# A change to a kernel

A Trainium2 kernel in raw Bass. Each change is traced through the code before it is run; then its result is given, and at the end why.

## The inputs

From the reference program:

~~~python
kernel_name = 'mk_vit_tower_d2_tok_img512_r4_8483b6'
~~~

The reference program's inputs, by name, type and shape:

~~~text
x: float32 [64, 3, 224, 224]
L0_tok_w: float32 [128, 768]
L0_tok_b: float32 [128]
L0_attn_Wq: float32 [128, 128]
L0_attn_Wk: float32 [128, 128]
L0_attn_Wv: float32 [128, 128]
L0_ffn_Wr: float32 [128, 8]
L0_ffn_W1: float32 [8, 128, 512]
L0_ffn_b1: float32 [8, 512]
L0_ffn_W2: float32 [8, 512, 128]
L0_ffn_b2: float32 [8, 128]
L1_attn_Wq: float32 [128, 128]
L1_attn_Wk: float32 [128, 128]
L1_attn_Wv: float32 [128, 128]
L1_attn_Wo: float32 [128, 128]
L1_attn_bo: float32 [128]
L1_attn_q_gamma: float32 [16]
L1_attn_q_beta: float32 [16]
L1_attn_k_gamma: float32 [16]
L1_attn_k_beta: float32 [16]
L1_ffn_Wg: float32 [128, 8]
L1_ffn_bg: float32 [8]
L1_ffn_W1: float32 [8, 128, 512]
L1_ffn_b1: float32 [8, 512]
L1_ffn_W2: float32 [8, 512, 128]
L1_ffn_b2: float32 [8, 128]
~~~

## The kernel

This version passes the check below. Parts that the changes do not touch are left out, as marked.

~~~python
from contextlib import ExitStack
import concourse.bass as bass
from concourse import mybir
ALU = mybir.AluOpType
ACT = mybir.ActivationFunctionType
F32 = mybir.dt.float32
BF16 = mybir.dt.bfloat16
X = mybir.AxisListType.X
IMAGES, CHANNELS, SIDE, PATCH = 64, 3, 224, 16
GRID = SIDE // PATCH
TOKENS = GRID * GRID
TILE = TOKENS // 2
D = 128
EXPERTS, FF = 8, 512
CHUNKS = FF // 128
ALL = IMAGES * TOKENS
UNITS = IMAGES // 2
TPU = 4
COLS = TPU * TILE
# ... lines 20 to 26 left out
def wait(eng, sem, value, apart=False):
    if isinstance(value, int) and value <= 0:
        return
    eng.wait_ge(sem, value)
    if apart and not isinstance(value, int):
        eng.sem_inc(PASSED[str(eng.engine)], 1)
# ... lines 33 to 40 left out
    def wait(self, eng):
        eng.wait_ge(self.sem, 16 * len(self.pairs))
class ExpertWeights:
    def __init__(self, sb, sem, w1, w2, b2):
        self.w1, self.w2, self.b2 = w1, w2, b2
        self.w1e = sb("w1_all", [128, EXPERTS, FF])
# ... lines 47 to 49 left out
    def load(self, sp, e):
        sp.dma_start(self.w1e[:, e, :], self.w1[e]).then_inc(self.sem, 16)
        sp.dma_start(self.w2e[:, e], self.w2[e].rearrange("(f p) d -> p f d", p=128)).then_inc(self.sem, 16)
        sp.dma_start(self.b2e[:, e, :], self.b2[e:e + 1].to_broadcast([128, D])).then_inc(self.sem, 16)
    def wait(self, eng):
        eng.wait_ge(self.sem, 48 * EXPERTS)
# ... lines 56 to 88 left out
def build(nc, x, L0_tok_w, L0_tok_b, L0_attn_Wq, L0_attn_Wk, L0_attn_Wv, L0_ffn_Wr, L0_ffn_W1, L0_ffn_b1,
# ... lines 90 to 92 left out
    with ExitStack() as ctx:
# ... lines 94 to 135 left out
        expert_w = ExpertWeights(sb, sem, L1_ffn_W1, L1_ffn_W2, L1_ffn_b2)
        second = attend_and_route(nc, sb, ps, sem, early, attn_w, wg_sb, bo_b, bg_b, gains, hd_dram, acc_dram, rows_dram,
                         ident, ident_b, ones, mask_qk, halfpow, made, groups, expert_w)
        routed = routed_experts(nc, sb, ps, sem, early, b1n_routed, expert_w, acc_dram, rows_dram, ident, groups)
# ... lines 140 to 163 left out
def embed_and_attend(nc, sb, ps, sem, early, made, groups, x, w_tok, b_tok, wq, wk, wv, wr, hd_dram, ident, ident_b, ones,
                     mask_qk, halfpow, logits_dram, xn_dram):
    with ExitStack() as ph:
        S = lambda name, shape, dt=F32: sb(name, shape, dt, ph)
        P = lambda name, shape, dt=F32: ps(name, shape, dt, ph)
# ... lines 169 to 172 left out
        w_nat = S("w_nat", [D, CHANNELS * PATCH * PATCH])
# ... lines 174 to 234 left out
        def load_weights(sp):
            sp.dma_start(w_nat[:], w_tok).then_inc(w_loaded, 16)
# ... lines 237 to 240 left out
        with nc.Block() as block:
# ... lines 242 to 258 left out
            def _(dve):
                st = Steps(dve, w_prep, 20, 0)
                dve.wait_ge(w_loaded, 16 * n_loads)
                wv5 = w_nat[:].rearrange("e (c p s j) -> e c s j p", c=CHANNELS, s=2, j=half)
# ... lines 263 to 656 left out
def topk_experts(nc, sb, ps, sem, early, wr_all, w1, b1n, w2, b2, hd_dram, ident, ones, logits_dram,
# ... lines 658 to 670 left out
    G = 512
# ... lines 672 to 674 left out
    FC = FF // 128
# ... lines 676 to 678 left out
    with ExitStack() as ph:
        S = lambda name, shape, dt=F32: sb(name, shape, dt, ph)
        P = lambda name, shape, dt=F32: ps(name, shape, dt, ph)
# ... lines 682 to 685 left out
        before = S("before_in_expert", [128, 128])
# ... lines 687 to 719 left out
        w1e = S("w1e", [128, 2, FF])
# ... lines 721 to 733 left out
        p_up = [P(f"p_up{i}", [128, G]) for i in range(2)]
# ... lines 735 to 752 left out
        def topk_sp(sp):
            def weights(e):
# ... lines 755 to 757 left out
                sp.dma_start(w1e[:, s, :], w1[e:e + 1].rearrange("e k f -> k (e f)")).then_inc(w_in[s], 16)
# ... lines 759 to 822 left out
        def topk_pe(pe):
# ... lines 824 to 830 left out
            pe.matmul(p_up[0][:, 0:2], ones[0:1, :], offs[:, 0:2], start=True, stop=False)
# ... lines 832 to 837 left out
            for i in range(len(STEPS)):
                pe.wait_ge(tallied, 2 * (i + 1))
                pe.matmul(p_up[i % 2][:, 0:2], same[:], cnt[:], start=False, stop=True).then_inc(summed, 1)
                if i + 1 < len(STEPS):
                    pe.matmul(p_up[(i + 1) % 2][:, 0:2], ones[0:1, :], offs[:, 0:2], start=True, stop=False)
# ... lines 843 to 881 left out
            def upper(n, f):
# ... lines 883 to 886 left out
                pe.matmul(p_up[f % 2][:], w1e[:, s, f * 128:(f + 1) * 128], xgT[:, n % 2, :],
# ... lines 888 to 916 left out
        def topk_act(act):
# ... lines 918 to 943 left out
            for n in range(GROUPS + 3):
# ... lines 945 to 948 left out
                for f in range(FC):
                    if live(n, 1, GROUPS):
# ... lines 951 to 955 left out
                        act.activation(hT[:, u % 2, f, :], p_up[f % 2][:], ACT.Gelu, bias=b1T[:, c:c + 1]
# ... lines 957 to 964 left out
        def topk_dve(dve):
# ... lines 966 to 988 left out
            for i, step in enumerate(STEPS):
# ... lines 990 to 1006 left out
                dve.tensor_scalar(enough[:], p_up[i % 2][:, 0:2], 0.0, None, ALU.is_ge, ALU.add,
# ... lines 1008 to 1165 left out
class Groups:
    G = 512
# ... lines 1168 to 1191 left out
        self.fill_tab = sb("fill_tab", [1, EXPERTS], I32)
        self.landed_f = sb("landed_f", [1, MOST + 2])
        self.landed_tab = sb("landed_tab", [1, MOST], I32)
        self.again = sb("same_expert_again", [1, MOST])
        self.behind = sb("behind_all", [1, MOST])
        self.tabs, self.cst, self.padded = sem("group_tables"), sem("r_const"), sem("padded")
        self.added = [sem(f"r_added{i}") for i in range(2)]
    def constants(self, pool):
        SIZE, GT, MOST, PER_EXPERT = self.SIZE, self.GT, self.MOST, self.PER_EXPERT
        kw = dict(allow_small_or_imprecise_dtypes=True)
        pool.memset(self.pad[:], 0.0).then_inc(self.cst, 1)
        pool.memset(self.one8[:], 1.0).then_inc(self.cst, 1)
        pool.iota(self.firsts[:], [[REGION, EXPERTS]], base=0, channel_multiplier=0, **kw).then_inc(self.cst, 1)
        pool.iota(self.steps[:], [[SIZE, PER_EXPERT]], base=0, channel_multiplier=0, **kw).then_inc(self.cst, 1)
        pool.iota(self.gnum[:], [[1, MOST]], base=0, channel_multiplier=0, **kw).then_inc(self.cst, 1)
        pool.iota(self.landed_f[:], [[16 * GT, MOST // 2 + 1], [0, 2]], base=16 * GT, channel_multiplier=0, **kw
                  ).then_inc(self.cst, 1)
        pool.iota(self.behind[:], [[0, MOST // 2], [SIZE, 2]], base=EXPERTS * REGION, channel_multiplier=0, **kw
                  ).then_inc(self.cst, 1)
        pool.wait_ge(self.cst, 7)
        pool.iota(self.pad[:, :, D], [[128, 2 * GT]], base=ALL, channel_multiplier=1, **kw).then_inc(self.cst, 1)
    def tables(self, dve):
        SIZE, GT, MOST, PER_EXPERT = self.SIZE, self.GT, self.MOST, self.PER_EXPERT
        st = Steps(dve, self.tabs, 100, 0)
        dve.wait_ge(self.cst, 8)
        st.mark(dve.tensor_copy(self.fill_tab[:], self.fill[0:1, :]))
        st.then(dve.tensor_tensor(self.counts[:], self.fill[0:1, :], self.firsts[:], ALU.subtract))
        st.then(dve.tensor_tensor(self.more[:], self.counts[:].unsqueeze(2).to_broadcast([1, EXPERTS, PER_EXPERT]),
                                  self.steps[:].unsqueeze(1).to_broadcast([1, EXPERTS, PER_EXPERT]), ALU.is_gt))
        st.then(dve.tensor_reduce(self.ngroups[:], self.more[:], X, ALU.add))
        st.mark(dve.tensor_tensor_scan(self.gend[:], self.one8[:], self.ngroups[:], 0.0, ALU.mult, ALU.add))
        st.then(dve.tensor_scalar(self.delta[:], self.ngroups[:], -float(SIZE), float(REGION), ALU.mult, ALU.add))
        last = self.delta[:, EXPERTS - 1:EXPERTS]
        st.then(dve.tensor_scalar(last, last, float(SIZE), None, ALU.add))
        st.then(dve.tensor_tensor(self.passed[:], self.gend[:].unsqueeze(1).to_broadcast([1, MOST, EXPERTS]),
                                  self.gnum[:].unsqueeze(2).to_broadcast([1, MOST, EXPERTS]), ALU.is_le))
        st.then(dve.tensor_reduce(self.ge[:], self.passed[:], X, ALU.add))
        st.then(dve.tensor_tensor(self.passed[:], self.passed[:], self.delta[:].unsqueeze(1).to_broadcast(
            [1, MOST, EXPERTS]), ALU.mult))
        st.then(dve.tensor_reduce(self.gr[:], self.passed[:], X, ALU.add))
        st.then(dve.scalar_tensor_tensor(self.gr[:], self.gnum[:], float(SIZE), self.gr[:], ALU.mult, ALU.add))
        st.then(dve.tensor_tensor(self.gr[:], self.gr[:], self.behind[:], ALU.min))
        st.mark(dve.tensor_copy(self.row_tab[:], self.gr[:]))
        st.mark(dve.memset(self.again[:, 0:1], 0.0))
        st.then(dve.tensor_tensor(self.again[:, 1:], self.ge[:, 1:], self.ge[:, 0:MOST - 1], ALU.is_equal))
        st.then(dve.scalar_tensor_tensor(self.landed_f[:, 1:MOST + 1], self.again[:], -16.0 * GT,
                                         self.landed_f[:, 1:MOST + 1], ALU.mult, ALU.add))
        st.mark(dve.tensor_copy(self.landed_tab[:], self.landed_f[:, 1:MOST + 1]))
        st.then(dve.tensor_scalar(self.ge[:], self.ge[:], float(EXPERTS - 1), None, ALU.min))
        st.mark(dve.tensor_copy(self.expert_tab[:], self.ge[:]))
        assert st.k == self.TABLES, st.k
    def wait(self, eng):
        eng.wait_ge(self.tabs, self.TABLES)
        eng.wait_ge(self.padded, 16 * (EXPERTS + 1))
    def pad_behind(self, sp):
        G = self.G
        sp.wait_ge(self.cst, 8)
        sp.dma_start(self.rows_dram[EXPERTS * REGION:EXPERTS * REGION + G, :].rearrange("(t p) c -> p t c", p=128),
                     self.pad[:]).then_inc(self.padded, 16)
    def pad_output(self, pool):
        for i in range(2 * self.GT):
            pool.dma_start(self.acc_dram[ALL + i * 128:ALL + (i + 1) * 128, :], self.pad[:, i, 0:D]
                           ).then_inc(self.added[i % 2], 16)
    def pad_regions(self, eng, experts):
        GT, SIZE = self.GT, self.SIZE
        eng.wait_ge(self.tabs, 1)
        for e in experts:
            at = eng.value_load(self.fill_tab[0:1, e:e + 1], min_val=e * REGION, max_val=e * REGION + ALL)
            eng.dma_start(self.rows_dram[bass.ds(at, SIZE), :].rearrange("(t p) c -> p t c", p=128),
                          self.pad[:, 0:GT, :]).then_inc(self.padded, 16)
def attend_and_route(nc, sb, ps, sem, early, w_nat, wg_sb, bo_b, bg_b, gains, hd_dram, acc_dram, rows_dram,
                     ident, ident_b, ones, mask_qk, halfpow, made, groups, expert_w):
    with ExitStack() as ph:
        S = lambda name, shape, dt=F32: sb(name, shape, dt, ph)
        P = lambda name, shape, dt=F32: ps(name, shape, dt, ph)
        U32 = mybir.dt.uint32
        center, head_of, tri, ones_b, lower_e = made.center, made.head_of, made.tri, made.ones_b, made.lower_e
        aux_l, aux_r, vals, token, base = made.aux_l, made.aux_r, made.vals, made.token, made.base
        PAIR = 2 * TILE
        BANKS = 6
# ... lines 1272 to 1277 stand in the diff
        h3 = S("h3", [TILE, 2, TPU, D])
        h3b = S("h3b", [TILE, 2, TPU, D])
        h3o = S("h3o", [TILE, 2, TPU, D])
        stats = S("a_stats", [TILE, TPU, 6])
        mv = S("a_mv", [TILE, 2, TPU, 2])
        vare = S("a_vare", [TILE, 2, TPU])
        rstd = S("a_rstd", [TILE, 2, TPU])
        xn = S("a_xn", [TILE, 2, TPU, D])
        xnT = S("a_xnT", [D, 2, COLS])
        qk = S("qk", [TILE, 2, TPU, 2 * D])
        sq = S("sq", [TILE, 2, TPU, 2 * D])
        var_h = S("var_h", [TILE, TPU * 2 * HEADS])
        var_e = S("var_e", [TILE, TPU * 2 * HEADS])
        root_t = S("root_t", [TILE, TPU * 2 * HEADS])
        rstd_h = S("rstd_h", [TILE, TPU * 2 * HEADS])
        qkn = S("qkn", [TILE, 2, TPU, 2 * D])
        q_var = S("q_var", [D, 4, LIVE, COLS])
        kT = S("kT", [D, 4, COLS])
        q_high, k_high = q_var[:].bitcast(BF16), kT[:].bitcast(BF16)
        var_of = S("var_of", [D, LIVE])
        wg_c = S("wg_centered", [D, EXPERTS])
        gains_var = S("gains_var", [D, LIVE, 2])
        negmax = S("a_negmax", [TILE, 2, TPU, HEADS], BF16)
        probsT = S("a_probsT", [TILE, 2, 2 * BANKS, 2 * PAIR])
        oT = S("oT", [D, 2, 2, PAIR])
        rsum = S("a_rsum", [TILE, 2, 2 * HEADS])
        o_n = S("o_n", [TILE, 2, TPU, D])
        o2T = S("o2T", [D, 2, COLS])
        h4 = S("h4", [TILE, 2, TPU, D])
        stats4 = S("stats4", [TILE, TPU, 6])
        mv4 = S("mv4", [TILE, 2, TPU, 2])
        vare4 = S("vare4", [TILE, 2, TPU])
        rstd4 = S("rstd4", [TILE, 2, TPU])
        minus4 = S("minus_mean4", [TILE, TPU])
        shift4 = S("shift4", [TILE, 2, TPU])
        row = S("routed_row", [TILE, ROWS, 2, TPU, ROW])
        h4T = S("h4T", [D, 2, COLS])
        lgs = S("lgs", [TILE, TPU, EXPERTS])
        oh = S("oh", [TILE, 2, TPU, EXPERTS])
        oh_b = S("oh_b", [TILE, TPU, EXPERTS], BF16)
        tmp8 = S("tmp8", [TILE, TPU, EXPERTS])
        best = S("best", [TILE, 2, TPU])
        lead = S("lead", [TILE, TPU])
        rest = S("rest", [TILE, TPU, EXPERTS])
        prio = S("prio", [TILE, TPU, EXPERTS])
        gap = S("gap", [TILE, TPU])
        e2 = S("e2", [TILE, TPU])
        w12 = S("w12", [TILE, 2, TPU])
        pos = S("pos", [TILE, TPU, EXPERTS])
        slot_f = S("slot_f", [TILE, 2, TPU])
        slot_u = S("slot_u", [TILE, ROWS, 2, TPU], U32)
        p_tr = P("a_p_tr", [128, 512])
        p_q = [P(f"a_p_q{i}", [128, 512]) for i in range(2)]
        p_max = [P(f"a_p_max{i}", [TILE, 512]) for i in range(2)]
        p_sc = [P(f"a_p_sc{i}", [TILE, 512]) for i in range(2)]
        p_av = P("a_p_av", [128, 512])
        p_trb = p_tr[:].bitcast(BF16)
        wmm, wcp = sem("a_w_mm"), sem("a_w_copied")
        N = {}
        def stage(name, per):
            N[name] = per
            return sem(name)
        h3_in = [sem(f"h3_in{i}") for i in range(2)]
        h3b_in = [sem(f"h3b_in{i}") for i in range(2)]
        ln = stage("a_ln", 12)
        rstd_r = stage("a_rstd_ready", 2)
        xn_turned, xnT_ready = sem("a_xn_turned"), sem("a_xnT_ready")
        qkv = stage("a_qkv", 4)
        qkv_act = stage("a_qkv_act", 4)
        head_var, head_rstd, qk_normed = sem("head_var"), stage("head_rstd", INVERSE_ROOT_STEPS), sem("qk_normed")
        q_turned, k_turned = sem("q_turned"), sem("k_turned")
        qT_ready, kT_ready = sem("qT_ready"), sem("kT_ready")
        maxmm = stage("a_max_mm", 2 * BANKS)
        maxed = stage("a_maxed", 2 * BANKS)
        m_turned, aux_ready = sem("m_turned"), sem("aux_ready")
        scored = stage("a_scored", 2 * BANKS)
        exped = stage("a_exp", 2 * BANKS)
        av = stage("a_av", 2)
        oT_ready = stage("oT_ready", 2)
        o_turned = stage("o_turned", 2)
# ... lines 1358 to 1378 left out
        def scatter_done(eng, u):
            if u >= 0:
                eng.wait_ge(scattered[u % ROWS], (u // ROWS + 1) * 16 * 2 * TPU)
        hd_view = hd_dram.rearrange("(t p) d -> p t d", p=TILE)
        acc_view = acc_dram[0:ALL, :].rearrange("(t p) d -> p t d", p=TILE)
        def sp_emit(sp):
            def emit(n, k):
# ... lines 1386 to 1388 left out
                if 2 <= n < 6:
                    for e in (2 * n - 4, 2 * n - 3):
                        expert_w.load(sp, e)
# ... lines 1392 to 1402 left out
        def pe_emit(pe):
            def turn(dst, src):
                return pe.transpose(dst, src, ident[0:src.shape[0], 0:src.shape[0]])
            def emit(n, k):
# ... lines 1407 to 1414 left out
                def max_products(i, u):
# ... lines 1416 to 1431 left out
                    for k, both in enumerate(zip(*spans)):
                        for p, (rows, v, q0, k0, size, c) in enumerate(both):
                            pe.matmul(p_max[p][:, c:c + size], high(q_high, rows, s4, v, (q0, TILE)),
# ... lines 1435 to 1438 left out
                def max_masks(i):
                    for p in range(2):
                        m = places(i + p)[0]
                        if m is None:
                            pe.matmul(p_max[p][:, 0:4 * TILE], ident_b[0:TILE, 0:TILE],
                                      mask_qk[:].unsqueeze(1).to_broadcast([TILE, 4, TILE]),
                                      start=False, stop=True, skip_group_check=True).then_inc(maxmm, 1)
                        else:
                            pe.matmul(p_max[p][:, 0:2 * PAIR].rearrange("p (h c) -> p h c", h=2)[:, :, TILE:PAIR],
# ... lines 1448 to 1493 left out
                def qkv_tile(t):
# ... lines 1495 to 1503 left out
                    pe.matmul(p_q[t % 2][0:TILE, 0:3 * D], xnT[:, u % 2, t * TILE:(t + 1) * TILE], wqkvT[:],
                              start=True, stop=True).then_inc(qkv, 1)
                def keep_fast(t):
# ... lines 1507 to 1518 left out
                    else:
                        done(pe, maxed, 12, UNITS - 1)
                        bank = p_max[t % 2]
                    pe.matmul(bank[0:TILE, 0:3 * D], xnT[:, (UNITS - 1) % 2, 0:TILE], wqkvT[:], start=True, stop=True)
# ... lines 1523 to 1610 left out
                    done(pe, slotted, N["slotted"], u - 5, 2)
                    for t in range(TPU):
                        last = turn(p_q[1][:, t * TILE:(t + 1) * TILE], qkn[:, u % 2, t, D:2 * D])
                    last.then_inc(k_turned, 1)
                def turn_h4():
                    if not on[6]:
                        return
                    u = n - 6
                    done(pe, ln4, N["ln4"], u, 1)
                    done(pe, qkv_act, 4, u + 4)
                    if not on[2]:
                        done(pe, qT_ready, 1, u + 3)
                        done(pe, h4T_ready, 1, u - 1)
                    for t in range(TPU):
                        last = turn(p_q[0][:, t * TILE:(t + 1) * TILE], h4[:, u % 2, t, :])
                    last.then_inc(h4_turned, 1)
                def gate():
                    if not on[6]:
                        return
                    u = n - 6
                    done(pe, h4T_ready, 1, u)
                    done(pe, slotted, N["slotted"], u - 1, 2)
                    if not on[3]:
                        done(pe, kT_ready, 1, u + 3)
                        done(pe, top, N["top2"], u - 1, 2)
                    for t in range(TPU):
                        last = pe.matmul(p_q[1][0:TILE, t * EXPERTS:(t + 1) * EXPERTS],
                                         h4T[:, u % 2, t * TILE:(t + 1) * TILE], wg_c[:], start=True, stop=True)
                    last.then_inc(gated, 1)
                def prefix():
                    if not on[7]:
                        return
                    u = n - 7
                    done(pe, top, N["top2"], u, TOP_ONE_HOT)
                    done(pe, qkv_act, 4, u + 5)
                    if not on[2]:
                        done(pe, kT_ready, 1, u + 4)
                    if not on[3]:
                        done(pe, slotted, N["slotted"], u - 1, 2)
                    end = 64 + (TPU + 1) * EXPERTS
                    pe.matmul(p_q[1][0:TILE, 64:64 + TPU * EXPERTS], tri[:], oh_b[:].rearrange("p t e -> p (t e)"),
                              start=True, stop=False, skip_group_check=True)
                    for b in range(TPU):
                        last = pe.matmul(p_q[1][0:TILE, 64 + (b + 1) * EXPERTS:end].rearrange("p (t e) -> p t e", e=EXPERTS),
                                         ones_b[:], oh_b[:, b:b + 1, :].to_broadcast([TILE, TPU - b, EXPERTS]),
                                         start=False, stop=(b == TPU - 1), skip_group_check=True)
                    last.then_inc(prefixed, 1)
                scores_and_max(6, 5, 8, 4)
                turn_xn()
                wo()
                turn_q_and_k()
                scores_and_max(8, 5, 10, 4)
                weigh(0, 0)
                qkv_tile(0)
                keep_fast(0)
                weigh(0, 1)
                qkv_tile(1)
                keep_fast(1)
                turn_m()
                scores_and_max(10, 5, 0, 3)
                qkv_tile(2)
                keep_fast(2)
                qkv_tile(3)
                keep_fast(3)
                turn_o(0)
                scores_and_max(0, 4, 2, 3)
                weigh(1, 0)
                turn_h4()
                prefix()
                weigh(1, 1)
                scores_and_max(2, 4, 4, 3)
                turn_o(1)
                gate()
                scores_and_max(4, 4, 6, 3)
                turn_o_n()
            early.wait(pe)
            pe.wait_ge(made.cfix, made.MADE)
            pe.matmul(p_tr[:, 0:D], w_nat[:, 0, :], center[:], start=True, stop=True)
            pe.matmul(p_tr[:, D:2 * D], w_nat[:, 1, :], center[:], start=True, stop=True)
            pe.transpose(p_tr[:, 2 * D:3 * D], w_nat[:, 2, :], ident[:])
# ... lines 1691 to 1697 stand in the diff
                def exps(lo, hi, skew):
                    if not on[skew]:
                        return
                    u = n - skew
                    for i in range(lo, hi):
                        if i == 0:
                            done(act, av, 2, u - 2)
                        done(act, scored, 12, u, i + 1)
                        act.activation(probsT[:, u % 2, i, :], p_sc[i % 2][:, 0:2 * PAIR], ACT.Exp).then_inc(exped, 1)
                def tile(t):
                    if not on[2]:
                        return
                    u = n - 2
                    done(act, qkv, 4, u, t + 1)
                    if t == 0:
                        done(act, qk_normed, 1, u - 2)
                        done(act, av, 2, u - 4)
                        done(act, head_var, 1, u - 2)
                    act.copy(qk[:, u % 2, t, :], p_q[t % 2][0:TILE, 0:2 * D])
                    act.activation(sq[:, u % 2, t, :], p_q[t % 2][0:TILE, 0:2 * D], ACT.Square)
                    act.copy(vals[:, u % 4, t, :, 0:HD],
                             p_q[t % 2][0:TILE, 2 * D:3 * D].rearrange("p (h s) -> p h s", h=HEADS)
                             ).then_inc(qkv_act, 1)
                def copy_oT(m):
                    if not on[5]:
                        return
                    u = n - 5
                    done(act, av, 2, u, m + 1)
                    if m == 0:
                        done(act, o_turned, 2, u - 1)
                    act.copy(oT[:, m].rearrange("p g c -> p (g c)"), p_av[:, 0:2 * PAIR]).then_inc(oT_ready, 1)
                if on[6]:
                    u = n - 6
                    done(act, o2_turned, 1, u)
                    act.copy(o2T[:, u % 2, :], p_tr[:, 0:COLS]).then_inc(o2T_ready, 1)
                exps(6, 8, 5)
                if on[2]:
                    u = n - 2
                    done(act, xn_turned, 1, u)
                    done(act, qkv, 4, u - 2)
                    act.copy(xnT[:, u % 2, :], p_tr[:, 0:COLS]).then_inc(xnT_ready, 1)
                if on[3]:
                    u = n - 3
                    done(act, q_turned, 1, u)
                    done(act, scored, 12, u - 4)
                    for v in range(LIVE):
                        last = act.activation(q_var[:, u % 4, v, :], p_q[0][:, 0:COLS], ACT.Identity,
                                              bias=gains_var[:, v, 1:2], scale=gains_var[:, v, 0:1])
                    last.then_inc(qT_ready, 1)
                    done(act, k_turned, 1, u)
                    act.activation(kT[:, u % 4, :], p_q[1][:, 0:COLS], ACT.Identity, bias=gains[:, 3:4],
                                   scale=gains[:, 2:3]).then_inc(kT_ready, 1)
                exps(8, 10, 5)
                tile(0)
                tile(1)
                copy_oT(0)
                exps(10, 12, 5)
                tile(2)
                tile(3)
                if on[6]:
                    u = n - 6
                    done(act, rstd4_r, 4, u)
                    scatter_done(act, u - ROWS)
                    for t in range(TPU):
                        last = act.activation(row[:, u % ROWS, 0, t, 0:D], h4[:, u % 2, t, :], ACT.Identity,
                                              bias=shift4[:, u % 2, t:t + 1], scale=rstd4[:, u % 2, t:t + 1])
                    last.then_inc(row_ready, 1)
                if on[7]:
                    done(act, top, N["top2"], n - 7)
                    act.activation(e2[:], gap[:], ACT.Exp).then_inc(e2_ready, 1)
                exps(0, 2, 4)
                if on[6]:
                    u = n - 6
                    done(act, h4_turned, 1, u)
                    done(act, gated, 1, u - 2)
                    act.copy(h4T[:, u % 2, :], p_q[0][:, 0:COLS]).then_inc(h4T_ready, 1)
                copy_oT(1)
                exps(2, 4, 4)
                if on[6]:
                    u = n - 6
# ... lines 1778 to 1786 left out
        def dve_emit(dve):
            def emit(n, k):
                on = [live(n, i, UNITS) for i in range(STAGES)]
                def maxes(lo, hi, skew):
# ... lines 1791 to 1793 left out
                    for i in range(lo, hi):
# ... lines 1795 to 1799 left out
                        src = p_max[i % 2][:, 0:4 * TILE]
# ... lines 1801 to 1928 left out
                if on[7]:
                    u = n - 7
                    scatter_done(dve, u - ROWS)
# ... lines 1932 to 1996 left out
            dve.tensor_copy(wqkvT[:], p_tr[:, 0:3 * D]).then_inc(wcp, 1)
# ... lines 1998 to 2051 left out
            straight(pool, emit, DEPTH, UNITS)
        def all_routed(eng):
            for s in h4_stored:
                eng.wait_ge(s, 16 * UNITS // 2)
            for i, s in enumerate(scattered):
                eng.wait_ge(s, 16 * 2 * TPU * len(range(i, UNITS, ROWS)))
            groups.wait(eng)
        return sp_emit, pe_emit, act_emit, dve_emit, pool_emit, all_routed
def routed_experts(nc, sb, ps, sem, early, b1n, expert_w, acc_dram, rows_dram, ident, groups):
    G, GT, MOST = groups.SIZE, groups.GT, groups.MOST
    expert_tab, row_tab, landed_tab = groups.expert_tab, groups.row_tab, groups.landed_tab
    FC = FF // 128
    U32 = mybir.dt.uint32
    assert MOST % 2 == 0
    with ExitStack() as ph:
        S = lambda name, shape, dt=F32: sb(name, shape, dt, ph)
        P = lambda name, shape, dt=F32: ps(name, shape, dt, ph)
        w1e = S("r_w1e", [128, 2, FF])
        w2e, b2e = expert_w.w2e, expert_w.b2e
        b1T = S("r_b1T", [128, EXPERTS * FC])
        idx = S("r_idx", [128, 4, GT], U32)
        wt = S("r_wt", [128, 4, GT])
        xg = S("r_xg", [128, 4, GT, ROW])
        xgT = S("r_xgT", [128, 2, G])
        hT = S("r_hT", [128, 2, FC, G])
        yb = S("r_yb", [128, 2, GT, D])
        yw = S("r_yw", [128, 4, GT, D])
        p_x = P("r_p_x", [128, 512])
        p_y = [P(f"r_p_y{i}", [128, 512 // D, D]) for i in range(2)]
        p_up = [P(f"r_p_up{i}", [128, 512]) for i in range(FC)]
        w1_taken = sem("r_w1_taken")
        b1_turned, b1_ready = sem("r_b1_turned"), sem("r_b1_ready")
        x_in = [sem(f"rows_in{i}") for i in range(4)]
        split, turned, xgT_ready = sem("row_split"), sem("r_xg_turned"), sem("r_xgT_ready")
        up, act_h, down, ybs, ywr = sem("r_up"), sem("silu"), sem("r_down"), sem("r_y_biased"), sem("r_y_weighted")
        added = groups.added
        DEPTH, UNROLL = 3, 4
        def finish(eng, s, per, u, at=None, apart=False):
            done(eng, s, per, u, at, MOST, apart)
        def dma_done(eng, sems, u, k, per):
            if isinstance(u, int):
                if u >= 0:
                    eng.wait_ge(sems[k % 2], (min(u, MOST - 2 + k % 2) // 2 + 2) * 16 * per)
            else:
                eng.wait_ge(sems[k % 2], (u - k % 2 + 4) * (8 * per))
        def rows_in(eng, u, k):
            if isinstance(u, int):
                eng.wait_ge(x_in[k % 4], (u // 4 + 1) * 16)
            else:
                eng.wait_ge(x_in[k % 4], (u - k % 4 + 4) * 4)
        def routed_sp(sp):
            def emit(n, k):
                if live(n, 0, MOST):
                    s = k % 4
                    r = sp.value_load(row_tab[0:1, span(n, 1)], min_val=0, max_val=EXPERTS * REGION + G)
                    finish(sp, turned, 1, n - 4)
                    finish(sp, split, 1, n - 4)
                    sp.dma_start(xg[:, s], rows_dram[bass.ds(r, G), :].rearrange("(t p) c -> p t c", p=128)
                                 ).then_inc(x_in[s], 16)
            software_pipeline(sp, emit, DEPTH, UNROLL, MOST)
        def routed_pool(pool):
            def emit(n, k):
                if live(n, 3, MOST):
                    u = n - 3
                    if isinstance(u, int) and u == 0:
                        for a in added:
                            pool.wait_ge(a, 16 * GT)
                    dma_done(pool, added, u - 2, (k - 5) % 2, GT)
                    if not isinstance(u, int) or u > 0:
                        most = 8 * GT * (MOST + 2)
                        at = pool.value_load(landed_tab[0:1, span(u, 1)], min_val=16 * GT, max_val=most)
                        wait(pool, added[(k - 4) % 2], at, apart=True)
                    finish(pool, ywr, 1, u, apart=True)
                    for t in range(GT):
                        pool.indirect_dma_start(acc_dram,
                                                bass.IndirectOffsetOnAxis(ap=idx[:, (k - 3) % 4, t:t + 1], axis=0),
                                                yw[:, (k - 3) % 4, t, :], None, compute_op=ALU.add
                                                ).then_inc(added[(k - 3) % 2], 16)
            software_pipeline(pool, emit, DEPTH, UNROLL, MOST)
            for a in added:
# ... lines 2132 to 2141 stand in the diff
                def lower(t):
                    if not live(n, 2, MOST):
                        return
                    u = n - 2
                    if t == 0:
                        finish(pe, act_h, FC, u)
                        finish(pe, ybs, 1, u - 2)
                    for f in range(FC):
                        last = pe.matmul(p_y[k % 2][:, t, :], hT[:, (k - 2) % 2, f, t * 128:(t + 1) * 128],
                                         w2e[:, bass.ds(e, 1), f, :], start=(f == 0), stop=(f == FC - 1))
                    if t == GT - 1:
                        last.then_inc(down, 1)
                for f in range(FC):
                    if live(n, 1, MOST):
                        u = n - 1
                        if f == 0:
                            finish(pe, w1_taken, 1, u)
                            finish(pe, xgT_ready, 1, u)
                        finish(pe, act_h, FC, u - 1, f + 1)
                        pe.matmul(p_up[f][:, 0:G], w1e[:, (k - 1) % 2, f * 128:(f + 1) * 128],
                                  xgT[:, (k - 1) % 2, :], start=True, stop=True).then_inc(up, 1)
                    if f % 2:
                        lower(f // 2)
                    if f == 1 and live(n, 0, MOST):
                        rows_in(pe, n, k)
                        finish(pe, xgT_ready, 1, n - 1)
                        for t in range(GT):
                            last = pe.transpose(p_x[:, t * 128:(t + 1) * 128], xg[:, k % 4, t, 0:D], ident[:])
                        last.then_inc(turned, 1)
            software_pipeline(pe, emit, DEPTH, UNROLL, MOST)
        def routed_act(act):
            act.wait_ge(b1_turned, 1)
            act.copy(b1T[:], p_y[0][:, 0, 0:EXPERTS * FC]).then_inc(b1_ready, 1)
            act.wait_ge(b1_ready, 1)
            def emit(n, k):
                if live(n, 1, MOST):
                    u = n - 1
                    e = act.value_load(expert_tab[0:1, span(u, 1)], min_val=0, max_val=EXPERTS - 1)
                    finish(act, down, 1, u - 2)
                for f in range(FC):
                    if live(n, 1, MOST):
                        finish(act, up, FC, u, f + 1, apart=True)
                        act.activation(hT[:, (k - 1) % 2, f, :], p_up[f][:, 0:G], ACT.Silu,
                                       bias=b1T[:, bass.ds(e * FC + f, 1)]).then_inc(act_h, 1)
                    if f == 1 and live(n, 0, MOST):
                        finish(act, turned, 1, n)
                        finish(act, up, FC, n - 2)
                        act.copy(xgT[:, k % 2, :], p_x[:, 0:G]).then_inc(xgT_ready, 1)
            software_pipeline(act, emit, DEPTH, UNROLL, MOST)
        def routed_dve(dve):
            expert_w.wait(dve)
            def emit(n, k):
                if live(n, 0, MOST):
                    taken = dve.value_load(expert_tab[0:1, span(n, 1)], min_val=0, max_val=EXPERTS - 1)
                    finish(dve, up, FC, n - 2, apart=True)
                    dve.tensor_copy(w1e[:, k % 2, :], expert_w.w1e[:, bass.ds(taken, 1), :].rearrange("p e f -> p (e f)")
                                    ).then_inc(w1_taken, 1)
                if live(n, 2, MOST):
                    u = n - 2
                    e = dve.value_load(expert_tab[0:1, span(u, 1)], min_val=0, max_val=EXPERTS - 1)
                    finish(dve, down, 1, u, apart=True)
                    dve.tensor_tensor(yb[:, k % 2], p_y[k % 2][:, 0:GT, :],
                                      b2e[:, bass.ds(e, 1), :].to_broadcast([128, GT, D]),
                                      ALU.add).then_inc(ybs, 1)
                    dma_done(dve, added, u - 4, k, GT)
                    finish(dve, split, 1, u)
                    finish(dve, ybs, 1, u, apart=True)
                    dve.tensor_tensor(yw[:, (k - 2) % 4], yb[:, k % 2],
                                      wt[:, (k - 2) % 4, :].unsqueeze(2).to_broadcast([128, GT, D]),
                                      ALU.mult).then_inc(ywr, 1)
                if live(n, 0, MOST):
                    rows_in(dve, n, k)
                    dma_done(dve, added, n - 4, k, GT)
                    finish(dve, ywr, 1, n - 4)
                    dve.tensor_copy(wt[:, k % 4, :], xg[:, k % 4, :, D + 1])
                    dve.tensor_copy(idx[:, k % 4, :], xg[:, k % 4, :, D]).then_inc(split, 1)
            software_pipeline(dve, emit, DEPTH, UNROLL, MOST)
        return routed_sp, routed_pe, routed_act, routed_dve, routed_pool
_INS = ['x', 'L0_tok_w', 'L0_tok_b', 'L0_attn_Wq', 'L0_attn_Wk', 'L0_attn_Wv', 'L0_ffn_Wr', 'L0_ffn_W1',
        'L0_ffn_b1', 'L0_ffn_W2', 'L0_ffn_b2', 'L1_attn_Wq', 'L1_attn_Wk', 'L1_attn_Wv', 'L1_attn_Wo', 'L1_attn_bo',
# ... lines 2222 to 2242 left out
~~~

## The check

Each version is built for the chip and then run in the instruction-level simulator with its race detector on. The run must end, and the outputs must be finite and agree with the reference within bounds. A version can fail by a data race, a semaphore race, a deadlock, NaN or inf, wrong values, a read of memory that it has not written, or a refusal by the build. The simulator fills memory that was never written with NaN and refuses most reads of bytes that still belong to an earlier tile. The race detector takes semaphore waits and drains, with what follows from them, as order. Queue order serves between TensorE's matmuls and transposes, except in the row-tile case below; on another engine it does not order a compute instruction's write after an earlier compute instruction's read, whatever the distance. It also counts as data races, when nothing orders them, two engines on one PSUM bank and 32-partition quadrant, reads included; two matmuls from different row tiles of one tiling mode into one bank and quadrant; and two Pool instructions in which different Q7 cores both read or both write the same 16 partitions, the cores being counted from each operand's start partition. A wait on an engine's compute instruction covers its earlier compute instructions. Most reads of SBUF or PSUM bytes last written under another tensor's name are refused, padding included.

## Change 1, to the kernel above

~~~diff
--- before.py
+++ after.py
@@ -1272,6 +1272,7 @@
         LIVE = 2
         STRIP = 32
         ORDER = (0, 2, 1, 3)
+        FILL = 12
         ROWS = 3
         wqkvT = S("wqkvT", [D, 3 * D])
         woT = S("woT", [D, D])
@@ -1691,7 +1692,12 @@
             pe.matmul(p_av[:, 0:EXPERTS], ones[:], wg_sb[:], start=True, stop=True)
             pe.transpose(p_tr[:, 3 * D:4 * D], w_nat[:, 3, :], ident[:]).then_inc(wmm, 1)
             pe.wait_ge(wcp, 8)
+            for i in range(FILL):
+                pe.matmul(p_max[i % 2][0:TILE, 0:3 * D], w_nat[:, 0, 0:TILE], wqkvT[:], start=True, stop=True)
             straight(pe, emit, DEPTH, UNITS)
+            scatter_done(pe, UNITS - 2)
+            for i in range(FILL):
+                pe.matmul(p_max[i % 2][0:TILE, 0:3 * D], xnT[:, (UNITS - 1) % 2, 0:TILE], wqkvT[:], start=True, stop=True)
         def act_emit(act):
             def emit(n, k):
                 on = [live(n, i, UNITS) for i in range(STAGES)]
@@ -2132,10 +2138,12 @@
                 pool.wait_ge(a, 16 * GT * (MOST // 2 + 1))
         def routed_pe(pe):
             early.wait(pe)
+            expert_w.wait(pe)
+            for b in range(3):
+                pe.matmul(p_up[b][:, 0:512], expert_w.w1e[:, b, 0:128], expert_w.w1e[:, b, :], start=True, stop=True)
             pe.transpose(p_y[0][:, 0, 0:EXPERTS * FC], b1n[:], ident[0:EXPERTS * FC, 0:EXPERTS * FC]
                          ).then_inc(b1_turned, 1)
             pe.wait_ge(b1_ready, 1)
-            expert_w.wait(pe)
             def emit(n, k):
                 if live(n, 2, MOST):
                     e = pe.value_load(expert_tab[0:1, span(n - 2, 1)], min_val=0, max_val=EXPERTS - 1)
~~~

### Trace

1. Hunks in order.
 - (a) Adds the constant FILL = 12.
 - (b) Before `straight(pe, ...)`, adds 12 matmuls into p_max[0/1][0:98, 0:384], reading w_nat[:, 0, 0:98] and wqkvT.
 - (c) After `straight`, adds `scatter_done(pe, UNITS - 2)` and 12 matmuls into the same banks, reading xnT slot 1 and wqkvT.
 - (d) In routed_pe, moves `expert_w.wait(pe)` ahead of the b1 transpose and adds three matmuls into p_up[0..2], reading expert_w.w1e.

2. Shapes. For (b) and (c), K is 128, the stationary side has 98 columns, and 384 fp32 outputs take 1536 bytes of one 2 KiB bank. For (d), K and M are 128 and 512 outputs fill one bank. All inputs are fp32 SBUF, and each output starts at partition 0. Nothing here invites a refusal.

3. Is wqkvT ready for (b)? `dve.tensor_copy(wqkvT[:], p_tr[:, 0:3 * D]).then_inc(wcp, 1)` writes it, and PE waits `wcp, 8` directly before the fill. The full list of wcp increments is left out, but a total of 8 is the wait under which the loop reads wqkvT. w_nat was already read by the printed preparation matmuls. No reader of p_max has work before maxmm, and the later products are also issued by PE. The accumulate flag of the first product is left out. The fill uses start=True, closes nothing that a later group holds open, and precedes all groups.

4. Wait value in (c). UNITS = 32, so u = 30, slot 30 % 3 = 0, and the value is (10 + 1) * 128 = 1408. Slot 0 serves units 0, 3, ..., 30, eleven units, for a total of 1408. The wait is reachable, and the scatters of unit 30 need no PE instruction after the loop. No deadlock arises.

5. Could DVE still be reading p_max? The last max products, for unit 31, run with skew 4 at n = 35 (also partly skew 3 at n = 34). Slots for unit 30 are made by DVE under `on[7]`, at n = 37, after those reads. The scatter of unit 30 needs its slots, so its completion covers the maxes. keep_fast uses the same banks from PE itself. This bank question closes.

6. xnT slot 1 holds unit 31, copied by ACT at n = 33 and read by qkv_tile in that trip. No later unit replaces it inside this phase.

7. Who waits for the fills of (c) before their inputs are reused? They carry no then_inc. The phase buffers belong to `with ExitStack() as ph`, which closes when attend_and_route returns its emitters. routed_experts then allocates from a fresh ExitStack. wqkvT is the first printed S of the old phase, 384 * 4 = 1536 bytes. r_w1e is the first of the new one, 2 * 512 * 4 = 4096 bytes. With the same starting point, r_w1e covers wqkvT.

8. What precedes the DVE write of r_w1e at n = 0? It has `expert_w.wait(dve)`, the value_load, `finish(dve, up, FC, n - 2, ...)` with n - 2 negative, then `dve.tensor_copy(w1e[:, k % 2, :], ...)`. all_routed adds h4_stored, scattered, tabs and padded. The last scatter, unit 31, follows `prefixed` of unit 31 at n = 38, inside the loop. It therefore covers old PE reads, keep_fast included, but not the twelve matmuls after the loop. They may be fast enough in time, yet no semaphore says so.

9. Is another order possible? ACT's b1T copy waits b1_turned, which PE raises after the fills, but DVE's first copy does not depend on it. The caller lines between the phases are left out, so a barrier there is not visible. Emitters returned separately with all_routed(eng) suggest one shared block with waits instead.

10. Hunk (d). `expert_w.wait(pe)` requires 48 * 8 = 384, supplied by 24 loads of 16 at n = 2..5. w1e is only read by PE and DVE. p_up[0..2] are first read by ACT after `up`, and each first real product uses start=True. Old readers of those banks precede the scatters of unit 31. The earlier wait cannot block the loads. It closes.

11. Weighing: values stay unaffected, since every fill result is overwritten or unread. The one open place is the tail fill reading wqkvT while DVE's first r_w1e copy may write the same bytes. On the printed waits it is unordered, so a data race is forecast, with the unseen caller as the main doubt.

Verdict before the run: it fails with a data race (chance of passing: 39 in 100).

### Result

The version read memory that it had not written, or went out of bounds.

~~~text
RuntimeError: Attempt to read data for sbuf tensor wqkvT (id: 143) accessed memory that's potentially conflicting with
  - r_w1e (line 95, 
~~~

## Trying a fix

Steps 7 and 8 found this: the message's wqkvT is what the tail fill reads, and r_w1e, in its cut second line, is what DVE's first copy writes. DVE needs a wait on a later PE instruction; `b1_turned` already marks one, without a new semaphore.

~~~diff
--- before.py
+++ after.py
@@ -2199,4 +2199,5 @@
         def routed_dve(dve):
             expert_w.wait(dve)
+            dve.wait_ge(b1_turned, 1)
             def emit(n, k):
                 if live(n, 0, MOST):
~~~

The b1 transpose follows all twelve tail matmuls on PE, so its increment covers their reads before DVE writes r_w1e. ACT already waits for the same count of 1, and nothing printed ahead of the transpose needs a routed DVE copy, so a deadlock is unlikely. By the printed sizes xnT lies under buffers such as yb, which DVE writes only after `down`. The unseen caller remains a small risk. Chance of passing: 88 in 100.

The patched version passed the check.

The run confirms that DVE's first copy lacked a wait on the tail fills; the patched version was not run on a chip. The patch cures the fault and keeps every fill. It gives up the overlap of that copy with the three `p_up` matmuls and the transpose. "By the printed sizes" is unsupported for `xnT` and `yb`: `pad_behind` fixes `GT` at 2, but the value of `ROW` is not printed, so that placement was a guess. No run tested hunk (d) alone.

## Why change 1 failed

The check refuses most reads of bytes last written under another tensor's name. Before the change, the scatters that `all_routed` awaits covered the old phase's `wqkvT` reads. That DVE waits through `all_routed` before its first copy is inferred, since the caller's lines are left out.

On a chip (not run) the read would be just as unordered. The fill results are unread, though, and the printed users of the banks overwrite them with `start=True`, so the outputs would not suffer.

The trace in hindsight. Steps 7 and 8 found the right pair and the missing order. Step 11 then went wrong by calling it only a data race: once the DVE write comes first, the refusal of a read under another name stops the run.

Step 8 noted that the fills "may be fast enough in time" and did not weigh the opposite case. The printed code had the material: twelve matmuls of 384 columns begin only after unit 30's scatters, while DVE's copy needs nothing from PE after unit 31.

Step 9 saw that ACT waits for `b1_turned` and DVE's first copy does not.

Step 6 was true but too narrow. It closed `xnT` with "No later unit replaces it inside this phase", although `xnT` has the same lifetime as `wqkvT` and the fills run at the phase's end. The arithmetic holds on recount: 1408 for slot 0, 384 for the weights, and 4096 bytes for `r_w1e` against 1536 for `wqkvT`.

To carry over. When dummy matmuls are added at the tail of a phase, check that every operand outlives the phase, or that the next phase's first write to those bytes is ordered after the dummy matmuls. If that write can come first, forecast a refused read of bytes last written under the new tensor's name as well as the race.
